# A change to a kernel

A Trainium2 kernel in Tile for eight cores. Each change is traced through the code before it is run; then its result is given, and at the end why.

## The inputs

From the reference program:

~~~python
kernel_name = 'mk_decoder_preln_d1_seqx_r4_b06325'
~~~

The reference program's inputs, by name, type and shape, before any split over the cores:

~~~text
x: bfloat16 [2, 512, 1024]
ctx_4096: bfloat16 [2, 1024, 1024]
L0_attn_Wq: bfloat16 [1024, 1024]
L0_attn_Wk: bfloat16 [1024, 1024]
L0_attn_Wv: bfloat16 [1024, 1024]
L0_attn_Wo: bfloat16 [1024, 1024]
L0_xattn_x1_scale: bfloat16 [1]
L0_xattn_x1_zp: bfloat16 [1]
L0_xattn_x2_scale: bfloat16 [1]
L0_xattn_x2_zp: bfloat16 [1]
L0_ffn_gate_w: bfloat16 [2752, 1024]
L0_ffn_up_w: bfloat16 [2752, 1024]
L0_ffn_down_w: bfloat16 [1024, 2752]
L0_ffn_gate_a: bfloat16 [16, 1024]
L0_ffn_gate_b: bfloat16 [2752, 16]
L0_ffn_up_a: bfloat16 [16, 1024]
L0_ffn_up_b: bfloat16 [2752, 16]
L0_ffn_down_a: bfloat16 [16, 2752]
L0_ffn_down_b: bfloat16 [1024, 16]
~~~

## The kernel

This version passes the check below.

~~~python
import math
import numpy as np
import concourse.bass as bass
import concourse.tile as tile
from concourse import mybir
from concourse.libnrt import ArmIdentity, get_dma_mask_from_physical
F32 = mybir.dt.float32
BF = mybir.dt.bfloat16
U8 = mybir.dt.uint8
ALU = mybir.AluOpType
ACTF = mybir.ActivationFunctionType
AX = mybir.AxisListType
GROUPS = [list(range(8))]
EPS = 1e-5
SHIFT = 34.0
LIMIT = 71.0
LOW = 16.0
SCALE = 1.0 / math.sqrt(32.0)
HT = [(128 * t, 128) for t in range(9)] + [(1152, 96), (1248, 128)]
ORDER = [*range(9), 10, 9]
def input_shard_spec():
    hg = ("core_b", "hbm")
    return {
        "x": ("core_a", None, None),
        "ctx_4096": ("core_a", None, None),
        "L0_attn_Wq": (hg, None),
        "L0_attn_Wk": (hg, None),
        "L0_attn_Wv": (hg, None),
        "L0_ffn_gate_w": ("hbm", None),
        "L0_ffn_up_w": ("hbm", None),
        "L0_ffn_down_w": (None, "hbm"),
        "L0_ffn_gate_b": ("hbm", None),
        "L0_ffn_up_b": ("hbm", None),
        "L0_ffn_down_a": (None, "hbm"),
    }
ARMS = 128
PHYSICAL = {ArmIdentity(k, n=ARMS).logical: k for k in range(ARMS)}
def _route(arm, rank):
    k = PHYSICAL[arm.logical - arm.logical % 8 + rank]
    return ArmIdentity(k, n=ARMS).pa, get_dma_mask_from_physical(int(arm), k)
def _tables():
    inv = 1.0 / 10000.0 ** (np.arange(0, 32, 2, dtype=np.float64) / 32)
    fr = np.arange(512, dtype=np.float64)[:, None] * inv[None, :]
    emb = np.concatenate([fr, fr], axis=-1)
    cos = np.tile(np.cos(emb).T, (4, 1)).astype(np.float32)
    sin = np.tile(np.sin(emb).T, (4, 1)).astype(np.float32)
    rotT = np.zeros((128, 128), np.float32)
    for h in range(4):
        for j in range(16):
            rotT[32 * h + 16 + j, 32 * h + j] = -1.0
            rotT[32 * h + j, 32 * h + 16 + j] = 1.0
    return (
        np.concatenate([cos, sin], axis=1).astype(mybir.dt.np(BF)),
        np.concatenate([rotT, np.eye(128, dtype=np.float32)], axis=1).astype(mybir.dt.np(BF)),
    )
def kernel(tc, ins, outs):
    nc = tc.nc
    out = outs[0]
    x, ctx = ins["x"], ins["ctx_4096"]
    cs_np, ri_np = _tables()
    cs_tab = nc.inline_tensor(cs_np, name="cs_tab")
    ri_tab = nc.inline_tensor(ri_np, name="ri_tab")
    ENG = mybir.EngineType
    with (
        tc.sbuf_pool(name="keep", bufs=1) as keep,
        tc.psum_pool(name="ps", bufs=2) as ps,
        tc.manual_schedule(engines={ENG.PE, ENG.Activation, ENG.SP, ENG.DVE}),
    ):
        pid_pe = nc.tensor.partition_id()
        woT = keep.tile([128, 8, 1024], BF, name="woT")
        cq = keep.tile([128, 8, 1024], BF, name="cq")
        gT = keep.tile([128, 8, 1376], BF, name="gT")
        uT = keep.tile([128, 8, 1376], BF, name="uT")
        dT = keep.tile([128, 11, 1024], BF, name="dT")
        aT = keep.tile([128, 8, 128], BF, name="aT")
        daT = keep.tile([128, 11, 128], BF, name="daT")
        bT = keep.tile([128, 1376], BF, name="bT")
        dbT = keep.tile([128, 1024], BF, name="dbT")
        ri = keep.tile([128, 256], BF, name="ri")
        rotT, ident = ri[:, 0:128], ri[:, 128:256]
        ones = keep.tile([128, 32], BF, name="ones")
        blk = keep.tile([128, 128], BF, name="blk")
        epst = keep.tile([128, 1], F32, name="epst")
        shift = keep.tile([128, 1], F32, name="shift")
        xown = keep.tile([128, 1024], BF, name="xown")
        qsc = keep.tile([128, 4], F32, name="qsc")
        qscb = keep.tile([128, 4], BF, name="qscb")
        att = tc.sbuf_pool(name="att", bufs=1)
        with (
            att as ap,
        ):
            tabs = ap.tile([128, 1024], BF, name="tabs")
            xr = ap.tile([128, 4, 1024], BF, name="xr")
            xnT = ap.tile([128, 8, 512], BF, name="xnT")
            wT = {n: ap.tile([128, 8, 256], BF, name="w" + n) for n in "qkv"}
            nc.scalar.preload_act_table_set("natural_log_exp_and_others")
            wz = keep.tile([128, 512], BF, name="wz")
            nc.vector.memset(wz[:], 0.0)
            pid_v = nc.vector.partition_id()
            def warm(n, w=[]):
                if n and not w:
                    w.append(ps.tile([128, 512], F32, name="av", bufs=1))
                for i in range(n):
                    nc.tensor.matmul(w[0][:], lhsT=wz[:, 0:128], rhs=wz[:], start=True, stop=True)
            warm(11)
            for t in range(4):
                nc.sync.dma_start(out=xr[:, t, :], in_=x[0, 128 * t : 128 * t + 128, :])
            nc.gpsimd.dma_start(out=ri[:], in_=ri_tab[:, :])
            for n, lo in (("q", 0), ("k", 0), ("t", 0), ("v", None), ("q", 128), ("k", 128)):
                if n == "t":
                    nc.sync.dma_start(out=tabs[:], in_=cs_tab[:, :])
                    continue
                w = ins["L0_attn_W" + n]
                if lo is None:
                    nc.sync.dma_start_transpose(out=wT[n][:], in_=w[:, :])
                else:
                    nc.sync.dma_start_transpose(
                        out=wT[n][:, :, lo : lo + 128], in_=w[lo : lo + 128, :]
                    )
            nc.vector.memset(ones[:], 1.0)
            nc.vector.memset(blk[:], 0.0)
            for r in range(4):
                nc.vector.memset(blk[32 * r : 32 * r + 32, 32 * r : 32 * r + 32], 1.0)
            nc.vector.memset(epst[:], EPS)
            nc.vector.memset(shift[:], -SHIFT)
            for i, n in enumerate(("x1_scale", "x1_zp", "x2_scale", "x2_zp")):
                nc.gpsimd.dma_start(
                    out=qscb[:, i : i + 1],
                    in_=ins["L0_xattn_" + n][None, :].broadcast_to([128, 1]),
                )
            gbn = keep.tile([128, 11, 128], BF, name="gbn")
            dbn = keep.tile([128, 8, 128], BF, name="dbn")
            send = keep.tile([128, 8, 2, 128], BF, name="send")
            nc.gpsimd.memset(send[:].bitcast(F32), 0.0)
            nc.gpsimd.memset(gbn[:].bitcast(F32), 0.0)
            nc.gpsimd.memset(dbn[:].bitcast(F32), 0.0)
            nc.gpsimd.memset(aT[:].bitcast(F32), 0.0)
            nc.gpsimd.memset(daT[:].bitcast(F32), 0.0)
            for t in range(4):
                nc.sync.dma_start(
                    out=cq[:, 2 * t : 2 * t + 2, :],
                    in_=ctx[0, 256 * t : 256 * t + 256, :].rearrange("(c p) f -> p c f", p=128),
                )
            pid_sp = nc.sync.partition_id()
            nc.sync.dma_start(out=xown[:], in_=x[0, bass.ds((pid_sp % 4) * 128, 128), :])
            nc.sync.dma_start_transpose(out=woT[:], in_=ins["L0_attn_Wo"][:, :])
            gw, uw, dw = (ins[f"L0_ffn_{n}_w"] for n in ("gate", "up", "down"))
            WCH = ((0, 384), (384, 768), (768, 1152), (1152, 1376))
            def load_gu(lo, hi):
                nc.sync.dma_start_transpose(out=gT[:, :, lo:hi], in_=gw[lo:hi, :])
                nc.sync.dma_start_transpose(out=uT[:, :, lo:hi], in_=uw[lo:hi, :])
            load_gu(*WCH[0])
            for off, n in ((0, "gate"), (32, "up")):
                b = ins[f"L0_ffn_{n}_b"]
                nc.gpsimd.dma_start(
                    out=gbn[:, 0:9, off : off + 16],
                    in_=b[0:1152, :].rearrange("(t p) r -> p t r", p=128),
                )
                nc.gpsimd.dma_start(out=gbn[0:96, 9, off : off + 16], in_=b[1152:1248, :])
                nc.gpsimd.dma_start(out=gbn[:, 10, off : off + 16], in_=b[1248:1376, :])
            nc.gpsimd.dma_start(
                out=dbn[:, :, 0:16], in_=ins["L0_ffn_down_b"].rearrange("(t p) r -> p t r", p=128)
            )
            cos, sin = tabs[:, 0:512], tabs[:, 512:1024]
            st = ap.tile([128, 4, 2, 6], F32, name="st")
            mv = ap.tile([128, 4, 2], F32, name="mv")
            rs = ap.tile([128, 4], F32, name="rs")
            qk = {}
            v = ap.tile([128, 4, 256], BF, name="v")
            junk = ap.tile([128, 1024], BF, name="junk")
            sm = ap.tile([128, 2], F32, name="sm")
            def stats1_act(t, i):
                nc.scalar.activation(
                    junk[:], xr[:, t, :], (ACTF.Identity, ACTF.Square)[i], accum_out=sm[:, i : i + 1]
                )
            def stats1_fin(t):
                nc.vector.tensor_scalar(mv[:, t, 0:1], sm[:, 0:1], 1.0 / 1024, None, op0=ALU.mult)
                nc.vector.tensor_tensor(sm[:, 0:1], mv[:, t, 0:1], mv[:, t, 0:1], op=ALU.mult)
                nc.vector.scalar_tensor_tensor(
                    mv[:, t, 1:2], sm[:, 1:2], 1.0 / 1024, sm[:, 0:1], op0=ALU.mult, op1=ALU.subtract
                )
                nc.vector.tensor_scalar(mv[:, t, 1:2], mv[:, t, 1:2], 0.0, None, op0=ALU.max)
            def rstd1(t):
                nc.scalar.activation(rs[:, t : t + 1], mv[:, t, 1:2], ACTF.Ln, bias=epst[:])
                nc.scalar.activation(rs[:, t : t + 1], rs[:, t : t + 1], ACTF.Exp, scale=-0.5)
            def stats1(t):
                for c in range(2):
                    nc.vector.bn_stats(st[:, t, c, :], xr[:, t, 512 * c : 512 * c + 512])
                nc.vector.bn_aggr(mv[:, t, :], st[:, t, :, :])
            xns = {}
            def normed(t):
                xns[t] = ap.tile([128, 1024], BF, name="xn", bufs=4)
                nc.vector.tensor_scalar(
                    xns[t][:], xr[:, t, :], mv[:, t, 0:1], rs[:, t : t + 1], op0=ALU.subtract, op1=ALU.mult
                )
            def flip(t, engines):
                tp = ps.tile([128, 8, 128], BF, name="tp", tag="a")
                for k in range(8):
                    nc.tensor.transpose(tp[:, k, :], xns[t][:, 128 * k : 128 * k + 128], ident)
                sl = slice(128 * t, 128 * t + 128)
                n = 8 // len(engines)
                for i, e in enumerate(engines):
                    kk = slice(n * i, n * i + n)
                    (nc.vector.tensor_copy if e == "v" else nc.scalar.copy)(xnT[:, kk, sl], tp[:, kk, :])
            qk0 = {n: ps.tile([128, 512], F32, name="qk0", tag="s") for n in "qk"}
            def proj0(t):
                for n in "qk":
                    for k in range(8):
                        nc.tensor.matmul(
                            qk0[n][:, 128 * t : 128 * t + 128], lhsT=wT[n][:, k, 0:128],
                            rhs=xnT[:, k, 128 * t : 128 * t + 128], start=(k == 0), stop=(k == 7),
                        )
            def rope(n, g, r, t1):
                t2 = ap.tile([128, 512], BF, name="t2", bufs=2)
                nc.vector.tensor_tensor(t2[:], r, sin, op=ALU.mult)
                o = ap.tile([128, 512], BF, name=f"o{n}{g}")
                nc.vector.tensor_tensor(o[:], t1[:], t2[:], op=ALU.add)
                qk[n, g] = o
            pq = {}
            def lazy(n, part):
                if n not in pq:
                    pq[n] = ps.tile([128, 512], F32, name="pqk", tag="a")
                p = pq[n]
                if part == "rot":
                    raw = ap.tile([128, 512], BF, name="raw", bufs=2)
                    nc.vector.tensor_copy(raw[:], p[:])
                    t1 = ap.tile([128, 512], BF, name="t1", bufs=2)
                    nc.vector.tensor_tensor(t1[:], p[:], cos, op=ALU.mult)
                    nc.tensor.matmul(p[:], lhsT=rotT, rhs=raw[:], start=True, stop=True)
                    rope(n, 1, p[:], t1)
                    return
                for k in range(*part):
                    nc.tensor.matmul(
                        p[:], lhsT=wT[n][:, k, 128:256], rhs=xnT[:, k, :], start=(k == 0), stop=(k == 7)
                    )
            def vproj(t, e=None):
                p = ps.tile([128, 256], F32, name="pv", tag="a")
                for k in range(8):
                    nc.tensor.matmul(
                        p[:], lhsT=xnT[:, k, 128 * t : 128 * t + 128], rhs=wT["v"][:, k, :],
                        start=(k == 0), stop=(k == 7),
                    )
                (nc.scalar.copy if e else nc.vector.tensor_copy)(v[:, t, :], p[:])
            stats1(0)
            stats1_act(1, 0)
            rstd1(0)
            stats1_act(1, 1)
            stats1(2)
            normed(0)
            rstd1(2)
            stats1(3)
            stats1_fin(1)
            rstd1(1)
            flip(0, "s")
            warm(8)
            normed(2)
            normed(1)
            rstd1(3)
            flip(2, "s")
            warm(2)
            normed(3)
            flip(1, "v")
            proj0(0)
            proj0(2)
            flip(3, "sv")
            proj0(1)
            proj0(3)
            r0 = {n: ps.tile([128, 512], F32, name="rot0", tag=t, bufs=1) for n, t in (("q", "av"), ("k", "den"))}
            raw0 = {}
            for n in "qk":
                raw0[n] = ap.tile([128, 512], BF, name="raw", bufs=2)
                nc.scalar.copy(raw0[n][:], qk0[n][:])
            t1 = {}
            for n in "qk":
                t1[n] = ap.tile([128, 512], BF, name="t1", bufs=2)
                nc.vector.tensor_tensor(t1[n][:], qk0[n][:], cos, op=ALU.mult)
                nc.tensor.matmul(r0[n][:], lhsT=rotT, rhs=raw0[n][:], start=True, stop=True)
            rope("q", 0, r0["q"][:], t1["q"])
            rope("k", 0, r0["k"][:], t1["k"])
            vproj(0, nc.scalar)
            vproj(1, nc.scalar)
            nc.vector.tensor_copy(qsc[:], qscb[:])
            inv = keep.tile([128, 2], F32, name="inv")
            nc.vector.reciprocal(inv[:, 0:1], qsc[:, 0:1])
            nc.vector.reciprocal(inv[:, 1:2], qsc[:, 2:3])
            nz = keep.tile([128, 2], F32, name="nz")
            nc.vector.tensor_scalar(nz[:, 0:1], qsc[:, 1:2], -1.0, None, op0=ALU.mult)
            nc.vector.tensor_scalar(nz[:, 1:2], qsc[:, 3:4], -1.0, None, op0=ALU.mult)
            ss = keep.tile([128, 1], F32, name="ss")
            nc.vector.tensor_tensor(ss[:], qsc[:, 0:1], qsc[:, 2:3], op=ALU.mult)
            es, acc = {}, {}
            def score(g, kc, half):
                if half == 0:
                    es[g, kc] = ap.tile([128, 4, 512], BF, name="es", bufs=3)
                s = ps.tile([128, 2, 512], F32, name="s", tag="s")
                for j in range(2):
                    h = 2 * half + j
                    nc.tensor.matmul(
                        s[:, j, :],
                        lhsT=qk["k", g][32 * h : 32 * h + 32, 128 * kc : 128 * kc + 128],
                        rhs=qk["q", g][32 * h : 32 * h + 32, :],
                        start=True, stop=True,
                    )
                nc.scalar.activation(
                    es[g, kc][:, 2 * half : 2 * half + 2, :], s[:], ACTF.Exp, scale=SCALE
                )
            def weigh(g, kc):
                if kc == 0:
                    acc[g] = (
                        ps.tile([128, 512], F32, name="av", bufs=1),
                        ps.tile([128, 512], F32, name="den", bufs=1),
                    )
                av, den = acc[g]
                for h in range(4):
                    nc.tensor.matmul(
                        av[32 * h : 32 * h + 32, :],
                        lhsT=v[:, kc, 128 * g + 32 * h : 128 * g + 32 * h + 32],
                        rhs=es[g, kc][:, h, :], start=(kc == 0), stop=(kc == 3),
                    )
                for h in range(4):
                    nc.tensor.matmul(
                        den[32 * h : 32 * h + 32, :], lhsT=ones[:, 0:32],
                        rhs=es[g, kc][:, h, :], start=(kc == 0), stop=(kc == 3),
                    )
                if kc == 3:
                    if g == 0:
                        rden, num = (ap.tile([128, 512], F32, name=n) for n in ("rden", "num"))
                        nc.vector.tensor_copy(rden[:], den[:])
                        nc.vector.tensor_copy(num[:], av[:])
                        acc[g] = num, rden
            def normalise(g):
                num, den = acc[g]
                if g == 0:
                    rden = den
                    nc.vector.reciprocal(rden[:], den[:])
                else:
                    rden = ap.tile([128, 512], F32, name="rden1")
                    nc.scalar.activation(rden[:], den[:], ACTF.Ln, scale=math.exp(-SHIFT))
                    nc.scalar.activation(rden[:], rden[:], ACTF.Exp, bias=shift[:], scale=-1.0)
                nc.vector.tensor_tensor(
                    send[:, bass.ds((pid_v // 4) * 4, 4), g, :],
                    num[:].rearrange("p (s t) -> p s t", s=4),
                    rden[:].rearrange("p (s t) -> p s t", s=4), op=ALU.mult,
                )
            def filler(n):
                w = ps.tile([128, 512], F32, name="fil", tag="a")
                for i in range(n):
                    nc.tensor.matmul(w[:], lhsT=wz[:, 0:128], rhs=wz[:], start=True, stop=True)
            steps = [(g, kc) for g in range(2) for kc in range(4)]
            n2 = ap.tile([128, 2, 2], F32, name="n2")
            sqs = {}
            def square(n, g):
                sqs[n, g] = ap.tile([128, 512], BF, name="sq", bufs=4)
                nc.vector.tensor_tensor(sqs[n, g][:], qk[n, g][:], qk[n, g][:], op=ALU.mult)
            def norms(n, g):
                p = ps.tile([128, 512], F32, name="nrm", tag="a")
                nc.tensor.matmul(p[:], lhsT=blk[:], rhs=sqs[n, g][:], start=True, stop=True)
                nc.vector.tensor_reduce(n2[:, "qk".index(n), g : g + 1], p[:], axis=AX.X, op=ALU.max)
            kb = ap.tile([128, 2], F32, name="kb")
            kb2 = ap.tile([128, 2], BF, name="kb2")
            def mean_k(g):
                nc.vector.tensor_reduce(kb[:, g : g + 1], qk["k", g][:], axis=AX.X, op=ALU.add)
                nc.vector.scalar_tensor_tensor(
                    kb2[:, g : g + 1], kb[:, g : g + 1], (LIMIT / LOW / 512) ** 2, kb[:, g : g + 1],
                    op0=ALU.mult, op1=ALU.mult,
                )
            unsafe = ap.tile([1, 1], mybir.dt.int32, name="unsafe")
            def verdict():
                p = ps.tile([128, 2], F32, name="pkb", tag="a")
                nc.tensor.matmul(p[:], lhsT=blk[:], rhs=kb2[:], start=True, stop=True)
                b2 = ap.tile([128, 4], F32, name="b2")
                nc.vector.tensor_tensor(b2[:, 0:2], n2[:, 0, :], n2[:, 1, :], op=ALU.mult)
                nc.vector.tensor_tensor(b2[:, 2:4], n2[:, 0, :], p[:], op=ALU.mult)
                ok = ap.tile([128, 4], BF, name="ok")
                nc.vector.tensor_scalar(ok[:], b2[:], (LIMIT / SCALE) ** 2, None, op0=ALU.is_le)
                p = ps.tile([32, 4], F32, name="cnt", tag="a")
                nc.tensor.matmul(p[:], lhsT=ones[:], rhs=ok[:], start=True, stop=True)
                c = ap.tile([1, 1], F32, name="cnt")
                nc.vector.tensor_reduce(c[:], p[0:1, :], axis=AX.X, op=ALU.add)
                nc.vector.tensor_scalar(unsafe[:], c[:], 512.0, None, op0=ALU.is_lt)
            fill = {
                0: [
                    lambda: mean_k(0), lambda: square("q", 0), lambda: square("k", 0),
                    lambda: vproj(2), lambda: lazy("q", (0, 4)),
                ],
                1: [lambda: lazy("q", (4, 8)), lambda: lazy("k", (0, 4))],
                2: [lambda: lazy("q", "rot"), lambda: lazy("k", (4, 8)), lambda: vproj(3)],
                3: [lambda: lazy("k", "rot"), lambda: square("q", 1), lambda: square("k", 1), lambda: norms("q", 0)],
                4: [lambda: norms("k", 0), lambda: norms("q", 1), lambda: mean_k(1)],
                5: [lambda: norms("k", 1), lambda: filler(1)],
                6: [lambda: verdict(), lambda: normalise(0), lambda: filler(1)],
            }
            for i, st_ in enumerate(steps):
                score(*st_, 0)
                score(*st_, 1)
                if i >= 1:
                    weigh(*steps[i - 1])
                for f in fill.get(i, ()):
                    f()
            ENGS = (ENG.PE, ENG.Activation, ENG.DVE)
            bad = nc.values_load(unsafe[0:1, 0:1], engines=ENGS, min_val=0, max_val=1)
            weigh(1, 3)
            normalise(1)
            for case in tc.Switch({e: bad for e in ENGS}, 2):
                if case == 0:
                    continue
                for g in range(2):
                    for h in range(4):
                        hs = slice(32 * h, 32 * h + 32)
                        for qt in range(4):
                            s = ps.tile([128, 512], F32, name="fs", tag="s")
                            nc.tensor.matmul(
                                s[:], lhsT=qk["q", g][hs, 128 * qt : 128 * qt + 128], rhs=qk["k", g][hs, :],
                                start=True, stop=True,
                            )
                            m = ap.tile([128, 2], F32, name="fm", bufs=2)
                            nc.vector.tensor_reduce(m[:, 0:1], s[:], axis=AX.X, op=ALU.max)
                            nc.vector.tensor_scalar(m[:, 0:1], m[:, 0:1], -SCALE, None, op0=ALU.mult)
                            e = ap.tile([128, 512], BF, name="fe", bufs=2)
                            nc.scalar.activation(
                                e[:], s[:], ACTF.Exp, bias=m[:, 0:1], scale=SCALE, accum_out=m[:, 1:2]
                            )
                            nc.vector.reciprocal(m[:, 1:2], m[:, 1:2])
                            nc.vector.tensor_scalar(e[:], e[:], m[:, 1:2], None, op0=ALU.mult)
                            p = ps.tile([128, 4, 128], BF, name="fp", tag="a")
                            for kc in range(4):
                                nc.tensor.transpose(p[:, kc, :], e[:, 128 * kc : 128 * kc + 128], ident)
                            eT = ap.tile([128, 4, 128], BF, name="feT", bufs=2)
                            nc.vector.tensor_copy(eT[:], p[:])
                            o = ps.tile([128, 128], F32, name="fo", tag="av", bufs=1)
                            for kc in range(4):
                                nc.tensor.matmul(
                                    o[hs, :], lhsT=v[:, kc, 128 * g + 32 * h : 128 * g + 32 * h + 32],
                                    rhs=eT[:, kc, :], start=(kc == 0), stop=(kc == 3),
                                )
                            nc.vector.tensor_copy(send[hs, bass.ds((pid_v // 4) * 4 + qt, 1), g, :], o[hs, :][:, None, :])
            for t in range(8):
                u = ap.tile([128, 1024], U8, name="cu", bufs=2)
                nc.gpsimd.tensor_scalar(u[:], cq[:, t, :], inv[:, 1:2], qsc[:, 3:4], op0=ALU.mult, op1=ALU.add)
                nc.gpsimd.tensor_scalar(cq[:, t, :], u[:], 1.0, nz[:, 1:2], op0=ALU.mult, op1=ALU.add)
        with (
            tc.sbuf_pool(name="mid", bufs=1) as mp,
        ):
            recv = keep.tile([128, 8, 256], BF, name="recv")
            with tc.collective(replica_groups=GROUPS, shared_outs=[recv[:]], sems=1) as cc:
                (sem,) = cc.sems
                n = cc.remote_dma_broadcast_einops(
                    recv[:], send[:].rearrange("p s g t -> p s (g t)"), remote_sem=sem,
                    rearrange="R p S f -> S p R f",
                )
                cc.wait_inc(sem, n, acquire=[recv[:]])
            wm = ps.tile([128, 512], F32, name="den", bufs=1)
            def warm2(n):
                for i in range(n):
                    nc.tensor.matmul(wm[:], lhsT=wz[:, 0:128], rhs=wz[:], start=True, stop=True)
            warm2(4)
            at = recv[:].rearrange("p r f -> p (r f)")
            nc.sync.dma_start_transpose(out=aT[:, :, 0:16], in_=ins["L0_ffn_gate_a"][:, :])
            nc.sync.dma_start_transpose(out=aT[:, :, 32:48], in_=ins["L0_ffn_up_a"][:, :])
            for ch in WCH[1:]:
                load_gu(*ch)
            tls = {n: mp.tile([128, 2, 128], BF, name="tl" + n) for n in "om"}
            for n in "om":
                nc.vector.memset(tls[n][:].bitcast(F32), 0.0)
            x1 = mp.tile([128, 1024], F32, name="x1")
            x2 = mp.tile([128, 1024], F32, name="x2")
            st2 = mp.tile([128, 2, 3, 6], F32, name="st2")
            mv2 = mp.tile([128, 2, 2], F32, name="mv2")
            rs2 = mp.tile([128, 2], F32, name="rs2")
            nm2 = mp.tile([128, 2], F32, name="nm2")
            def stat(i, c, src):
                nc.vector.bn_stats(st2[:, i, c, :], src)
            def norm(i, src):
                nc.vector.bn_aggr(mv2[:, i, :], st2[:, i, :, :])
                nc.scalar.activation(rs2[:, i : i + 1], mv2[:, i, 1:2], ACTF.Ln, bias=epst[:])
                nc.scalar.activation(rs2[:, i : i + 1], rs2[:, i : i + 1], ACTF.Exp, scale=-0.5)
                nc.vector.tensor_scalar(nm2[:, i : i + 1], mv2[:, i, 0:1], -1.0, None, op0=ALU.mult)
            CH = ((0, 512, "a"), (512, 256, "a"), (768, 256, "av"))
            xp = []
            for j, (lo, n, tag) in enumerate(CH):
                sl = slice(lo, lo + n)
                o = ps.tile([128, n], F32, name="pm", tag=tag, bufs=2 if tag == "a" else 1)
                xp.append(o)
                nc.tensor.matmul(o[:], lhsT=ident, rhs=xown[:, sl], start=True, stop=False)
                for k in range(8):
                    nc.tensor.matmul(
                        o[:], lhsT=at[:, bass.ds((pid_pe // 4) * 1024 + 128 * k, 128)], rhs=woT[:, k, sl],
                        start=False, stop=(k == 7),
                    )
                stat(0, j, o[:])
            norm(0, x1)
            warm2(14)
            q1 = mp.tile([128, 1024], BF, name="q1")
            rsi = mp.tile([128, 1], F32, name="rsi")
            nc.vector.tensor_tensor(rsi[:], rs2[:, 0:1], inv[:, 0:1], op=ALU.mult)
            bi = mp.tile([128, 1], F32, name="bi")
            nc.vector.scalar_tensor_tensor(
                bi[:], nm2[:, 0:1], rsi[:], qsc[:, 1:2], op0=ALU.mult, op1=ALU.add
            )
            f = mp.tile([128, 1024], U8, name="f")
            nc.vector.tensor_scalar(f[:, 0:512], xp[0][:], rsi[:], bi[:], op0=ALU.mult, op1=ALU.add)
            nc.scalar.activation(f[:, 512:768], xp[1][:], ACTF.Identity, bias=bi[:], scale=rsi[:])
            nc.scalar.activation(f[:, 768:1024], xp[2][:], ACTF.Identity, bias=bi[:], scale=rsi[:])
            nc.vector.tensor_scalar(q1[:, 0:512], f[:, 0:512], 1.0, nz[:, 0:1], op0=ALU.mult, op1=ALU.add)
            nc.vector.tensor_scalar(q1[:, 512:1024], f[:, 512:1024], 1.0, nz[:, 0:1], op0=ALU.mult, op1=ALU.add)
            def transposed(src, dst):
                for c in range(2):
                    p = ps.tile([128, 4, 128], BF, name="ptr", tag="s")
                    for k in range(4):
                        kk = 4 * c + k
                        nc.tensor.transpose(p[:, k, :], src[:, 128 * kk : 128 * kk + 128], ident)
                    if c == 0:
                        nc.vector.tensor_copy(dst[:, 0:4, :], p[:])
                    else:
                        nc.scalar.copy(dst[:, 4:8, :], p[:])
            q1T = mp.tile([128, 8, 128], BF, name="q1T")
            for (lo, n, _), p in zip(CH, xp):
                nc.scalar.copy(x1[:, lo : lo + n], p[:])
            transposed(q1, q1T)
            for j, (lo, n, tag) in enumerate(CH):
                sl = slice(lo, lo + n)
                o = ps.tile([128, n], F32, name="pm", tag=tag, bufs=2 if tag == "a" else 1)
                for k in range(8):
                    nc.tensor.matmul(o[:], lhsT=q1T[:, k, :], rhs=cq[:, k, sl], start=(k == 0), stop=(k == 7))
                nc.vector.scalar_tensor_tensor(x2[:, sl], o[:], ss[:], x1[:, sl], op0=ALU.mult, op1=ALU.add)
                stat(1, j, x2[:, sl])
            norm(1, x2)
            warm2(10)
            h = mp.tile([128, 1024], BF, name="h")
            nc.vector.tensor_tensor(bi[:], nm2[:, 1:2], rs2[:, 1:2], op=ALU.mult)
            nc.vector.tensor_scalar(
                h[:, 0:512], x2[:, 0:512], mv2[:, 1, 0:1], rs2[:, 1:2], op0=ALU.subtract, op1=ALU.mult
            )
            nc.scalar.activation(h[:, 512:1024], x2[:, 512:1024], ACTF.Identity, bias=bi[:], scale=rs2[:, 1:2])
            hT = mp.tile([128, 8, 128], BF, name="hT")
            transposed(h, hT)
            for t0, tag in ((0, "av"), (8, "den")):
                p = ps.tile([128, 8, 128], BF, name="pb", tag=tag, bufs=1)
                for t in range(t0, min(t0 + 8, 11)):
                    lo, n = HT[t]
                    nc.tensor.transpose(p[:, t - t0, 0:n], gbn[0:n, t, :], ident[0:n, 0:n])
                if t0 == 0:
                    nc.vector.tensor_copy(bT[:, 0:1024], p[:].rearrange("p t f -> p (t f)"))
                else:
                    nc.vector.tensor_copy(bT[:, 1024:1152], p[:, 0, :])
                    nc.vector.tensor_copy(bT[:, 1152:1248], p[:, 1, 0:96])
                    nc.vector.tensor_copy(bT[:, 1248:1376], p[:, 2, :])
            tc.keep_in_program_order(nc.scalar.preload_act_table(ACTF.Silu))
            hall = mp.tile([128, 8, 1024], BF, name="hall")
            with tc.collective(replica_groups=GROUPS, shared_outs=[hall[:]], sems=1) as cc:
                (sem,) = cc.sems
                n = cc.remote_dma_broadcast_einops(
                    hall[:], hT[:].rearrange("p k t -> p (k t)"), remote_sem=sem, repeat="R p f -> S p R f",
                )
                cc.wait_inc(sem, n, acquire=[hall[:]])
            nc.sync.dma_start_transpose(out=daT[:, 0:10, 0:16], in_=ins["L0_ffn_down_a"][:, 0:1280])
            nc.sync.dma_start_transpose(out=daT[:, 10:11, 0:16], in_=ins["L0_ffn_down_a"][:, 1248:1376])
            nc.sync.dma_start_transpose(out=dT[:, 0:10, :], in_=dw[:, 0:1280])
            nc.sync.dma_start_transpose(out=dT[:, 10:11, :], in_=dw[:, 1248:1376])
            pall = [mp.tile([128, 512], BF, name=f"pall{c}") for c in range(2)]
            yall = [mp.tile([128, 8, 256], BF, name=f"yall{c}") for c in range(4)]
            for y in yall:
                nc.gpsimd.memset(y[:].bitcast(F32), 0.0)
            def gate_up(hx, name, between=lambda: None):
                hid = mp.tile([128, 11, 128], BF, name="hid" + name)
                tp = ps.tile([128, 128], F32, name="tlp", tag="a")
                for k in range(8):
                    nc.tensor.matmul(tp[:], lhsT=aT[:, k, :], rhs=hx[:, k, :], start=(k == 0), stop=(k == 7))
                tl = tls[name]
                nc.vector.tensor_copy(tl[0:16, 0, :], tp[0:16, :])
                nc.vector.tensor_copy(tl[32:48, 1, :], tp[32:48, :])
                for t0 in range(0, 11, 4):
                    tiles = [HT[t] for t in ORDER[t0 : t0 + 4]]
                    gu = ps.tile([128, 2, 4, 128], F32, name="gu", tag="s")
                    gp, up = gu[:, 0], gu[:, 1]
                    for i, (lo, m) in enumerate(tiles):
                        for w, p, r0 in ((gT, gp, 0), (uT, up, 1)):
                            for k in range(8):
                                nc.tensor.matmul(
                                    p[0:m, i, :], lhsT=w[:, k, lo : lo + m], rhs=hx[:, k, :],
                                    start=(k == 0), stop=False,
                                )
                            nc.tensor.matmul(
                                p[0:m, i, :], lhsT=bT[:, lo : lo + m], rhs=tl[:, r0, :],
                                start=False, stop=True,
                            )
                    sg = mp.tile([128, 4, 128], F32, name="sg", bufs=2)
                    full = [(0, len(tiles), 128)] if t0 < 8 else [(0, 2, 128), (2, 3, 96)]
                    for a, b, m in full:
                        nc.scalar.activation(sg[0:m, a:b, :], gp[0:m, a:b, :], ACTF.Silu)
                        nc.vector.tensor_tensor(
                            hid[0:m, t0 + a : t0 + b, :], up[0:m, a:b, :], sg[0:m, a:b, :], op=ALU.mult
                        )
                    if t0 == 4:
                        between()
                return hid
            mate = (pid_v // 2) * 2 + (1 - (pid_v % 2))
            hT2 = mp.tile([128, 8, 128], BF, name="hT2")
            def pick_mate():
                nc.vector.tensor_copy(
                    hT2[:].rearrange("p k t -> p (k t)"),
                    hall[:].rearrange("p r f -> p (r f)")[:, bass.ds(mate * 1024, 1024)],
                )
            hid_o = gate_up(hT, "o", pick_mate)
            p = ps.tile([128, 8, 128], BF, name="pdb", tag="a")
            for t in range(8):
                nc.tensor.transpose(p[:, t, :], dbn[:, t, :], ident)
            nc.vector.tensor_copy(dbT[:], p[:].rearrange("p t f -> p (t f)"))
            hid_m = gate_up(hT2, "m")
            def down_lora(hid, name):
                tp = ps.tile([128, 128], F32, name="dlp", tag="a")
                for i, t in enumerate(ORDER):
                    m = HT[t][1]
                    nc.tensor.matmul(tp[:], lhsT=daT[0:m, t, :], rhs=hid[0:m, i, :], start=(i == 0), stop=(i == 10))
                dl = mp.tile([128, 128], BF, name="dl" + name)
                nc.vector.tensor_copy(dl[:], tp[:])
                return dl
            dn = [0]
            def down(hid, dl, width, done):
                for c in range(1024 // width):
                    sl = slice(width * c, width * c + width)
                    p = ps.tile([128, width], F32, name="pd", tag=("av", "den")[dn[0] % 2], bufs=1)
                    dn[0] += 1
                    for i, t in enumerate(ORDER):
                        m = HT[t][1]
                        nc.tensor.matmul(
                            p[:], lhsT=hid[0:m, i, :], rhs=dT[0:m, t, sl], start=(i == 0), stop=False,
                        )
                    nc.tensor.matmul(p[:], lhsT=dl[:], rhs=dbT[:, sl], start=False, stop=True)
                    done(c, sl, p)
            dl_o = down_lora(hid_o, "o")
            dl_m = down_lora(hid_m, "m")
            with tc.collective(
                replica_groups=GROUPS, shared_outs=[t[:] for t in pall + yall], sems=6
            ) as cc:
                def send_to(arm, rank, dst, src, sem):
                    pa, mask = _route(arm, rank)
                    cc.remote_dma(
                        dst, src, remote_sem=sem, pid=pa.pnc, routing_id=pa.rid, dma_engine_mask=mask
                    )
                    return mask.bit_count()
                def arrivals(arm, me, senders):
                    me = PHYSICAL[arm.logical - arm.logical % 8 + me]
                    return sum(
                        get_dma_mask_from_physical(PHYSICAL[arm.logical - arm.logical % 8 + r], me).bit_count()
                        for r in senders
                    )
                def mate_done(c, sl, p):
                    part = mp.tile([128, 512], BF, name=f"part{c}")
                    nc.scalar.copy(part[:], p[:])
                    for arm in tc.SwitchCoreId([ENG.Pool], n=ARMS):
                        r = arm.logical % 8
                        send_to(arm, r ^ 1, pall[c][:], part[:], cc.sems[c])
                        cc.wait_inc(cc.sems[c], arrivals(arm, r, [r ^ 1]), acquire=[pall[c][:]])
                down(hid_m, dl_m, 512, mate_done)
                def own_done(c, sl, p):
                    if c % 2 == 0:
                        m = slice(256 * c, 256 * c + 512)
                        nc.vector.tensor_tensor(
                            x2[:, m], x2[:, m], pall[c // 2][:], op=ALU.add,
                        )
                    nc.vector.tensor_tensor(yall[c][:, 0, :], p[:], x2[:, sl], op=ALU.add)
                    for arm in tc.SwitchCoreId([ENG.Pool], n=ARMS):
                        r = arm.logical % 8
                        if r:
                            send_to(arm, 0, yall[c][:, r, :], yall[c][:, 0, :], cc.sems[2 + c])
                        else:
                            cc.wait_inc(
                                cc.sems[2 + c], arrivals(arm, 0, range(1, 8)), acquire=[yall[c][:, 1:8, :]]
                            )
                    nc.sync.dma_start(
                        out=out.rearrange("b (s p) f -> p (b s) f", p=128)[:, :, sl], in_=yall[c][:]
                    )
                down(hid_o, dl_o, 256, own_done)
~~~

## The check

Each version is built for the chip and then run in the instruction-level simulator with its race detector on. The run must end, and the outputs must be finite and agree with the reference within bounds. A version can fail by a data race, a semaphore race, a deadlock, NaN or inf, wrong values, a read of memory that it has not written, or a refusal by the build. The simulator fills memory that was never written with NaN and refuses most reads of bytes that still belong to an earlier tile. Tile gives a tile its slot at its first write; tiles of one tag take their slots in the order in which the code first writes them, while other ready work may be reordered; a deadlock over slots is found when the kernel is built.

## Change 1, to the kernel above

~~~diff
--- before.py
+++ after.py
@@ -283,6 +283,8 @@
             inv = keep.tile([128, 2], F32, name="inv")
             nc.vector.reciprocal(inv[:, 0:1], qsc[:, 0:1])
             nc.vector.reciprocal(inv[:, 1:2], qsc[:, 2:3])
+            lninv = keep.tile([128, 1], F32, name="lninv")
+            nc.scalar.activation(lninv[:], inv[:, 0:1], ACTF.Ln)
             nz = keep.tile([128, 2], F32, name="nz")
             nc.vector.tensor_scalar(nz[:, 0:1], qsc[:, 1:2], -1.0, None, op0=ALU.mult)
             nc.vector.tensor_scalar(nz[:, 1:2], qsc[:, 3:4], -1.0, None, op0=ALU.mult)
@@ -311,37 +313,47 @@
                         ps.tile([128, 512], F32, name="den", bufs=1),
                     )
                 av, den = acc[g]
-                for h in range(4):
-                    nc.tensor.matmul(
-                        av[32 * h : 32 * h + 32, :],
-                        lhsT=v[:, kc, 128 * g + 32 * h : 128 * g + 32 * h + 32],
-                        rhs=es[g, kc][:, h, :], start=(kc == 0), stop=(kc == 3),
-                    )
-                for h in range(4):
-                    nc.tensor.matmul(
-                        den[32 * h : 32 * h + 32, :], lhsT=ones[:, 0:32],
-                        rhs=es[g, kc][:, h, :], start=(kc == 0), stop=(kc == 3),
-                    )
+                def values():
+                    for h in range(4):
+                        nc.tensor.matmul(
+                            av[32 * h : 32 * h + 32, :],
+                            lhsT=v[:, kc, 128 * g + 32 * h : 128 * g + 32 * h + 32],
+                            rhs=es[g, kc][:, h, :], start=(kc == 0), stop=(kc == 3),
+                        )
+                def sums():
+                    for h in range(4):
+                        nc.tensor.matmul(
+                            den[32 * h : 32 * h + 32, :], lhsT=ones[:, 0:32],
+                            rhs=es[g, kc][:, h, :], start=(kc == 0), stop=(kc == 3),
+                        )
+                for part in (sums, values) if (g, kc) == (1, 3) else (values, sums):
+                    part()
                 if kc == 3:
                     if g == 0:
                         rden, num = (ap.tile([128, 512], F32, name=n) for n in ("rden", "num"))
                         nc.vector.tensor_copy(rden[:], den[:])
                         nc.vector.tensor_copy(num[:], av[:])
                         acc[g] = num, rden
-            def normalise(g):
-                num, den = acc[g]
-                if g == 0:
-                    rden = den
-                    nc.vector.reciprocal(rden[:], den[:])
-                else:
-                    rden = ap.tile([128, 512], F32, name="rden1")
-                    nc.scalar.activation(rden[:], den[:], ACTF.Ln, scale=math.exp(-SHIFT))
-                    nc.scalar.activation(rden[:], rden[:], ACTF.Exp, bias=shift[:], scale=-1.0)
+            def ship(g, num, rden, s0, n):
+                sl = slice(128 * s0, 128 * (s0 + n))
                 nc.vector.tensor_tensor(
-                    send[:, bass.ds((pid_v // 4) * 4, 4), g, :],
-                    num[:].rearrange("p (s t) -> p s t", s=4),
-                    rden[:].rearrange("p (s t) -> p s t", s=4), op=ALU.mult,
-                )
+                    send[:, bass.ds((pid_v // 4) * 4 + s0, n), g, :],
+                    num[:, sl].rearrange("p (s t) -> p s t", s=n),
+                    rden[:, sl].rearrange("p (s t) -> p s t", s=n), op=ALU.mult,
+                )
+            def invert0():
+                nc.vector.reciprocal(acc[0][1][:], acc[0][1][:])
+            def finish():
+                num, den = acc[1]
+                rden = ap.tile([128, 512], F32, name="rden1")
+                weigh(1, 3)
+                nc.scalar.activation(rden[:], den[:], ACTF.Ln, scale=math.exp(-SHIFT))
+                for c in range(2):
+                    sl = slice(256 * c, 256 * c + 256)
+                    nc.scalar.activation(rden[:, sl], rden[:, sl], ACTF.Exp, bias=shift[:], scale=-1.0)
+                ship(0, *acc[0], 0, 4)
+                for c in range(2):
+                    ship(1, num, rden, 2 * c, 2)
             def filler(n):
                 w = ps.tile([128, 512], F32, name="fil", tag="a")
                 for i in range(n):
@@ -388,7 +400,7 @@
                 3: [lambda: lazy("k", "rot"), lambda: square("q", 1), lambda: square("k", 1), lambda: norms("q", 0)],
                 4: [lambda: norms("k", 0), lambda: norms("q", 1), lambda: mean_k(1)],
                 5: [lambda: norms("k", 1), lambda: filler(1)],
-                6: [lambda: verdict(), lambda: normalise(0), lambda: filler(1)],
+                6: [lambda: verdict(), invert0, lambda: filler(1)],
             }
             for i, st_ in enumerate(steps):
                 score(*st_, 0)
@@ -399,10 +411,9 @@
                     f()
             ENGS = (ENG.PE, ENG.Activation, ENG.DVE)
             bad = nc.values_load(unsafe[0:1, 0:1], engines=ENGS, min_val=0, max_val=1)
-            weigh(1, 3)
-            normalise(1)
             for case in tc.Switch({e: bad for e in ENGS}, 2):
                 if case == 0:
+                    finish()
                     continue
                 for g in range(2):
                     for h in range(4):
@@ -427,7 +438,7 @@
                                 nc.tensor.transpose(p[:, kc, :], e[:, 128 * kc : 128 * kc + 128], ident)
                             eT = ap.tile([128, 4, 128], BF, name="feT", bufs=2)
                             nc.vector.tensor_copy(eT[:], p[:])
-                            o = ps.tile([128, 128], F32, name="fo", tag="av", bufs=1)
+                            o = ps.tile([128, 128], F32, name="fo", tag="a")
                             for kc in range(4):
                                 nc.tensor.matmul(
                                     o[hs, :], lhsT=v[:, kc, 128 * g + 32 * h : 128 * g + 32 * h + 32],
@@ -454,6 +465,16 @@
                 for i in range(n):
                     nc.tensor.matmul(wm[:], lhsT=wz[:, 0:128], rhs=wz[:], start=True, stop=True)
             warm2(4)
+            pb = ps.tile([128, 16, 128], BF, name="pb", tag="s")
+            pdb = ps.tile([128, 8, 128], BF, name="pdb", tag="s")
+            for t, (lo, n) in enumerate(HT):
+                nc.tensor.transpose(pb[:, t, 0:n], gbn[0:n, t, :], ident[0:n, 0:n])
+            for t in range(8):
+                nc.tensor.transpose(pdb[:, t, :], dbn[:, t, :], ident)
+            nc.scalar.copy(bT[:, 0:1152], pb[:, 0:9, :].rearrange("p t f -> p (t f)"))
+            nc.scalar.copy(bT[:, 1152:1248], pb[:, 9, 0:96])
+            nc.scalar.copy(bT[:, 1248:1376], pb[:, 10, :])
+            nc.scalar.copy(dbT[:], pdb[:].rearrange("p t f -> p (t f)"))
             at = recv[:].rearrange("p r f -> p (r f)")
             nc.sync.dma_start_transpose(out=aT[:, :, 0:16], in_=ins["L0_ffn_gate_a"][:, :])
             nc.sync.dma_start_transpose(out=aT[:, :, 32:48], in_=ins["L0_ffn_up_a"][:, :])
@@ -470,39 +491,42 @@
             nm2 = mp.tile([128, 2], F32, name="nm2")
             def stat(i, c, src):
                 nc.vector.bn_stats(st2[:, i, c, :], src)
-            def norm(i, src):
+            bi = mp.tile([128, 2], F32, name="bi")
+            def norm(i, scale, bias):
                 nc.vector.bn_aggr(mv2[:, i, :], st2[:, i, :, :])
                 nc.scalar.activation(rs2[:, i : i + 1], mv2[:, i, 1:2], ACTF.Ln, bias=epst[:])
-                nc.scalar.activation(rs2[:, i : i + 1], rs2[:, i : i + 1], ACTF.Exp, scale=-0.5)
                 nc.vector.tensor_scalar(nm2[:, i : i + 1], mv2[:, i, 0:1], -1.0, None, op0=ALU.mult)
-            CH = ((0, 512, "a"), (512, 256, "a"), (768, 256, "av"))
+                nc.scalar.activation(rs2[:, i : i + 1], rs2[:, i : i + 1], ACTF.Exp, scale=-0.5, bias=scale)
+                nc.scalar.activation(
+                    bi[:, i : i + 1], nm2[:, i : i + 1], ACTF.Identity, scale=rs2[:, i : i + 1], bias=bias
+                )
+            CH = ((0, 384, "a"), (384, 384, "a"), (768, 256, "av"))
             xp = []
             for j, (lo, n, tag) in enumerate(CH):
                 sl = slice(lo, lo + n)
                 o = ps.tile([128, n], F32, name="pm", tag=tag, bufs=2 if tag == "a" else 1)
                 xp.append(o)
                 nc.tensor.matmul(o[:], lhsT=ident, rhs=xown[:, sl], start=True, stop=False)
+            for j, (lo, n, tag) in enumerate(CH):
+                sl, o = slice(lo, lo + n), xp[j]
                 for k in range(8):
                     nc.tensor.matmul(
                         o[:], lhsT=at[:, bass.ds((pid_pe // 4) * 1024 + 128 * k, 128)], rhs=woT[:, k, sl],
                         start=False, stop=(k == 7),
                     )
                 stat(0, j, o[:])
-            norm(0, x1)
-            warm2(14)
+            norm(0, lninv[:], qsc[:, 1:2])
+            warm2(12)
             q1 = mp.tile([128, 1024], BF, name="q1")
-            rsi = mp.tile([128, 1], F32, name="rsi")
-            nc.vector.tensor_tensor(rsi[:], rs2[:, 0:1], inv[:, 0:1], op=ALU.mult)
-            bi = mp.tile([128, 1], F32, name="bi")
-            nc.vector.scalar_tensor_tensor(
-                bi[:], nm2[:, 0:1], rsi[:], qsc[:, 1:2], op0=ALU.mult, op1=ALU.add
-            )
             f = mp.tile([128, 1024], U8, name="f")
-            nc.vector.tensor_scalar(f[:, 0:512], xp[0][:], rsi[:], bi[:], op0=ALU.mult, op1=ALU.add)
-            nc.scalar.activation(f[:, 512:768], xp[1][:], ACTF.Identity, bias=bi[:], scale=rsi[:])
-            nc.scalar.activation(f[:, 768:1024], xp[2][:], ACTF.Identity, bias=bi[:], scale=rsi[:])
-            nc.vector.tensor_scalar(q1[:, 0:512], f[:, 0:512], 1.0, nz[:, 0:1], op0=ALU.mult, op1=ALU.add)
-            nc.vector.tensor_scalar(q1[:, 512:1024], f[:, 512:1024], 1.0, nz[:, 0:1], op0=ALU.mult, op1=ALU.add)
+            cols = [slice(lo, lo + n) for lo, n, _ in CH]
+            rsi, zero = rs2[:, 0:1], nz[:, 0:1]
+            nc.vector.tensor_scalar(f[:, cols[0]], xp[0][:], rsi, bi[:, 0:1], op0=ALU.mult, op1=ALU.add)
+            for c in (1, 2):
+                nc.scalar.activation(f[:, cols[c]], xp[c][:], ACTF.Identity, bias=bi[:, 0:1], scale=rsi)
+            nc.scalar.activation(q1[:, cols[1]], f[:, cols[1]], ACTF.Identity, bias=zero)
+            for c in (0, 2):
+                nc.vector.tensor_scalar(q1[:, cols[c]], f[:, cols[c]], 1.0, zero, op0=ALU.mult, op1=ALU.add)
             def transposed(src, dst):
                 for c in range(2):
                     p = ps.tile([128, 4, 128], BF, name="ptr", tag="s")
@@ -524,27 +548,16 @@
                     nc.tensor.matmul(o[:], lhsT=q1T[:, k, :], rhs=cq[:, k, sl], start=(k == 0), stop=(k == 7))
                 nc.vector.scalar_tensor_tensor(x2[:, sl], o[:], ss[:], x1[:, sl], op0=ALU.mult, op1=ALU.add)
                 stat(1, j, x2[:, sl])
-            norm(1, x2)
-            warm2(10)
+            norm(1, 0.0, 0.0)
+            warm2(9)
             h = mp.tile([128, 1024], BF, name="h")
-            nc.vector.tensor_tensor(bi[:], nm2[:, 1:2], rs2[:, 1:2], op=ALU.mult)
-            nc.vector.tensor_scalar(
-                h[:, 0:512], x2[:, 0:512], mv2[:, 1, 0:1], rs2[:, 1:2], op0=ALU.subtract, op1=ALU.mult
-            )
-            nc.scalar.activation(h[:, 512:1024], x2[:, 512:1024], ACTF.Identity, bias=bi[:], scale=rs2[:, 1:2])
+            for lo, hi in ((0, 512), (512, 640)):
+                nc.vector.tensor_scalar(
+                    h[:, lo:hi], x2[:, lo:hi], mv2[:, 1, 0:1], rs2[:, 1:2], op0=ALU.subtract, op1=ALU.mult
+                )
+            nc.scalar.activation(h[:, 640:1024], x2[:, 640:1024], ACTF.Identity, bias=bi[:, 1:2], scale=rs2[:, 1:2])
             hT = mp.tile([128, 8, 128], BF, name="hT")
             transposed(h, hT)
-            for t0, tag in ((0, "av"), (8, "den")):
-                p = ps.tile([128, 8, 128], BF, name="pb", tag=tag, bufs=1)
-                for t in range(t0, min(t0 + 8, 11)):
-                    lo, n = HT[t]
-                    nc.tensor.transpose(p[:, t - t0, 0:n], gbn[0:n, t, :], ident[0:n, 0:n])
-                if t0 == 0:
-                    nc.vector.tensor_copy(bT[:, 0:1024], p[:].rearrange("p t f -> p (t f)"))
-                else:
-                    nc.vector.tensor_copy(bT[:, 1024:1152], p[:, 0, :])
-                    nc.vector.tensor_copy(bT[:, 1152:1248], p[:, 1, 0:96])
-                    nc.vector.tensor_copy(bT[:, 1248:1376], p[:, 2, :])
             tc.keep_in_program_order(nc.scalar.preload_act_table(ACTF.Silu))
             hall = mp.tile([128, 8, 1024], BF, name="hall")
             with tc.collective(replica_groups=GROUPS, shared_outs=[hall[:]], sems=1) as cc:
@@ -602,10 +615,6 @@
                     hall[:].rearrange("p r f -> p (r f)")[:, bass.ds(mate * 1024, 1024)],
                 )
             hid_o = gate_up(hT, "o", pick_mate)
-            p = ps.tile([128, 8, 128], BF, name="pdb", tag="a")
-            for t in range(8):
-                nc.tensor.transpose(p[:, t, :], dbn[:, t, :], ident)
-            nc.vector.tensor_copy(dbT[:], p[:].rearrange("p t f -> p (t f)"))
             hid_m = gate_up(hT2, "m")
             def down_lora(hid, name):
                 tp = ps.tile([128, 128], F32, name="dlp", tag="a")
@@ -616,18 +625,17 @@
                 nc.vector.tensor_copy(dl[:], tp[:])
                 return dl
             dn = [0]
-            def down(hid, dl, width, done):
-                for c in range(1024 // width):
-                    sl = slice(width * c, width * c + width)
-                    p = ps.tile([128, width], F32, name="pd", tag=("av", "den")[dn[0] % 2], bufs=1)
-                    dn[0] += 1
-                    for i, t in enumerate(ORDER):
-                        m = HT[t][1]
-                        nc.tensor.matmul(
-                            p[:], lhsT=hid[0:m, i, :], rhs=dT[0:m, t, sl], start=(i == 0), stop=False,
-                        )
-                    nc.tensor.matmul(p[:], lhsT=dl[:], rhs=dbT[:, sl], start=False, stop=True)
-                    done(c, sl, p)
+            def down(hid, dl, width, c, done):
+                sl = slice(width * c, width * c + width)
+                p = ps.tile([128, width], F32, name="pd", tag=("av", "den")[dn[0] % 2], bufs=1)
+                dn[0] += 1
+                for i, t in enumerate(ORDER):
+                    m = HT[t][1]
+                    nc.tensor.matmul(
+                        p[:], lhsT=hid[0:m, i, :], rhs=dT[0:m, t, sl], start=(i == 0), stop=False,
+                    )
+                nc.tensor.matmul(p[:], lhsT=dl[:], rhs=dbT[:, sl], start=False, stop=True)
+                done(c, sl, p)
             dl_o = down_lora(hid_o, "o")
             dl_m = down_lora(hid_m, "m")
             with tc.collective(
@@ -652,7 +660,6 @@
                         r = arm.logical % 8
                         send_to(arm, r ^ 1, pall[c][:], part[:], cc.sems[c])
                         cc.wait_inc(cc.sems[c], arrivals(arm, r, [r ^ 1]), acquire=[pall[c][:]])
-                down(hid_m, dl_m, 512, mate_done)
                 def own_done(c, sl, p):
                     if c % 2 == 0:
                         m = slice(256 * c, 256 * c + 512)
@@ -671,4 +678,7 @@
                     nc.sync.dma_start(
                         out=out.rearrange("b (s p) f -> p (b s) f", p=128)[:, :, sl], in_=yall[c][:]
                     )
-                down(hid_o, dl_o, 256, own_done)
+                for c in range(2):
+                    down(hid_m, dl_m, 512, c, mate_done)
+                    down(hid_o, dl_o, 256, 2 * c, own_done)
+                    down(hid_o, dl_o, 256, 2 * c + 1, own_done)
~~~

### Trace

1. The diff, in order.
 - `lninv`: a new [128,1] F32 `keep` tile and an ACT `Ln` of `inv[:, 0:1]`.
 - `weigh`: split into `values`/`sums`; `sums` goes first for (1,3).
 - `normalise` becomes `ship`, `invert0` and `finish`. `finish` touches `av`, `den`, `rden1` and `send`, and runs in Switch case 0. Fallback `fo` moves from tag `av` to tag `a`.
 - `pb` (two banks) and `pdb` (one bank) move to tag `s` after `warm2(4)`, evacuated by ACT.
 - `norm` takes `scale` and `bias`, and `bi` becomes [128,2]. `CH` is 384/384/256, and identity matmuls are hoisted.
 - `f`/`q1`/`h` column splits change; warm counts change.
 - `down` does one chunk per call, and mate and own chunks interleave.

2. `lninv`. Its source is `nc.vector.reciprocal(inv[:, 0:1], qsc[:, 0:1])`, just above, after `tensor_copy(qsc[:], qscb[:])` and the gpsimd DMA into `qscb`. Could ACT and DVE wait on each other here? DVE's earlier work is `rope`, which needs the rotation matmuls, and those need `raw0` copies earlier on ACT. No edge returns to this `Ln`. A non-positive scale would give a bad logarithm; the printed lines do not show the value, but it is a quantisation step that the code inverts, so positive is the natural reading.

3. `weigh`. The closures use `kc`, `g`, `av`, `den` and are called at once, so nothing binds late. For (1,3), `sums` writes `den` with stop, then `values` writes `av`. They are separate tiles of separate tags, so separate banks, and the order cannot disturb either accumulation. The groups begin at kc=0 with start=True and continue without it.

4. Does `finish` see the right tiles? `num, den = acc[1]` runs before `weigh(1, 3)`. `acc[1]` was set at kc=0, in loop trip i=5, and only g=0 reassigns it, so `num` is `av` and `den` is `den`. `es[1,3]` was written by `score` in trip 7; with `bufs=3`, (1,1), (1,2) and (1,3) hold the three slots and nothing follows.
 - `Ln` reads all 512 columns of `den`; two `Exp` write halves 0:256 and 256:512 in place.
 - `ship(1, num, rden, 0, 2)` reads columns 0:256 into `send` slots base+0..1; `ship(1, ..., 2, 2)` reads 256:512 into base+2..3.
 - `ship(0, *acc[0], 0, 4)` expands to num, rden. `rden` was inverted in place by `invert0` in trip 6, after trip 4 ran `weigh(0,3)` and copied `den`.
 - The vector product has one PSUM input and one SBUF input, within the Trainium skill's PSUM rule of at most one PSUM tensor input.

5. The other arm. When `bad` is 1, neither `ship` runs, but the fallback loops g=0..1, h=0..3, qt=0..3 and writes every 32-partition strip of four slots for both g. `send` is complete on either path.
 Could the fallback wait for a slot that nobody frees? `av` and `den` of `acc[1]` are still live in the Switch, since `finish` reads them. `fo` asking for tag `av` would now be dangerous, but the diff has `o = ps.tile([128, 128], F32, name="fo", tag="a")`. Tag `a` alternates `fp`, `fo`; `fp` is freed by `tensor_copy(eT[:], p[:])` before `fo` is read out, and `fo` by the copy into `send`. Two slots suffice.

6. After the Switch, `wm` takes `den` and `xp[2]` takes `av`. Their predecessors' last accessors are in case 0, so the releases must take effect after the Switch on both paths. How the builder places a release whose accessor is in an arm is not printed. The Switch is scheduled as a unit, and `wm` and `xp` are written after it, so no instruction of the arm waits on them.

7. PSUM size. Tag `s`: the score tile is 2·512·4 = 4096 bytes, `pb` is 16·128·2 = 4096 bytes, `pdb` 2048. Two slots make four banks, tag `a` two, `av` and `den` one each: eight, unchanged.
 Does any read of `pb` touch unwritten bytes? t=0..8 fill 128 columns each, t=9 fills 96, t=10 fills 128. The copies read `pb[:, 0:9, :]`, `pb[:, 9, 0:96]`, `pb[:, 10, :]`. Destination widths are 1152, 96 and 128, totalling 1376. The first copy crosses from bank 0 into bank 1; the Trainium skill's advanced details page says trn2 reads several banks with one instruction. Each transpose output lies in one bank, at t·256 bytes, with an even element count. `pdb` is filled by eight 128-column transposes. All closed.
 The sources `gbn`, `dbn` are memset and loaded early through tiles Tile tracks.

8. `norm(0, lninv[:], qsc[:, 1:2])`. `rs2` = exp(-0.5·ln(var+eps) + ln(1/s)) = rstd/s, the old `rsi`. `bi[:,0]` = nm2·rs2 + zp, the old `bi`. Is the unscaled `rs2[:,0]` still read anywhere? `x1` copies raw `xp`; `h` reads column 1 only. For i=1 the biases are 0.0: `rs2` = rstd, `bi` = -mean·rstd, as before. `nm2` is written by DVE before the ACT `Identity`, and Tile orders it. Any rounding difference may flip an occasional u8 step, which is small.

9. `CH`. Columns 0:384, 384:768, 768:1024 cover 1024. The largest tile is 1536 bytes, under one bank. Hoisting opens three accumulation groups at once, which would be harmful in a shared bank: the Trainium skill's PSUM page says a second `first_mm` clears the bank's bits. Here `xp[0]` and `xp[1]` occupy the two slots of `a` and `xp[2]` that of `av`, so three banks. The groups stay independent.
 `f` is written on `cols[0..2]`; `q1` reads 1 on ACT, 0 and 2 on DVE. `h` is covered by 0:512, 512:640, 640:1024. The second `pm` tiles of tag `a` wait for the first ones' readers, `stat`, `f` and the `x1` copies, all issued earlier, so no cycle appears.

10. Interleaved `down`. The `pd` sequence is m0 `av`, o0 `den`, o1 `av`, m1 `den`, o2 `av`, o3 `den`. m1 needs o0's add into `yall[0]`, which follows the add of `pall[0]` on DVE, which needs the mate's m0. Every rank sends m0 first on Pool, so that is satisfied.
 Could rank 0 hold up its mate? Rank 0's Pool order is send part0, wait pall0, wait yall0 and yall1 from ranks 1..7, send part1. Those seven ranks need only first-half partials for yall0 and yall1 and send without waiting for rank 0's part1. Rank 1 then waits for part1 before yall2, and rank 0 sends it before waiting for yall2. No cycle.
 Semaphores: mate c uses `sems[0..1]`, own c=0..3 uses `sems[2..5]`; each is waited once with the same counts. The x2 slices at c=0 and 2 are 0:512 and 512:1024, matching `pall[0]`, `pall[1]`. `dbT` is written long before.

11. No definite fault was found. The riskiest new access is the `av`/`den` lifetime across the Switch, closed in the fallback by `tag="a"` on `fo`; what remains is the builder's handling of releases from one arm and the sign of the scale. The forecast is a pass.

Verdict before the run: it passes the check (chance of passing: 83 in 100).

### Result

The version passed the check.

## Why change 1 passed

A near version deadlocked:

~~~text
concourse.bass_interp.DeadlockException: Deadlock detected!
Tile fo_681 (needed by I-682, InstMatmult from kernel.py::443) is waiting for a slot of tag 'av' of pool 'ps' (bufs=1); all of that tag's slots are held by av_573.
If the tiles on a line above must be live at the same time, raise bufs= for their tag or give some of them another tag.
Core 0, ins I-683, InstMatmult from kernel.py::443 deadlocked waiting for instruction I-682, InstMatmult from kernel.py::443 to start in instruction I-683
Core 0, ins I-684, InstMatmult from kernel.py::443 deadlocked waiting for instruction I-683, InstMatmult from kernel.py::443 to start in instruction I-684
[cut]
~~~

From that version to this one:

~~~diff
--- before.py
+++ after.py
@@ -439,5 +439,5 @@
                             eT = ap.tile([128, 4, 128], BF, name="feT", bufs=2)
                             nc.vector.tensor_copy(eT[:], p[:])
-                            o = ps.tile([128, 128], F32, name="fo", tag="av", bufs=1)
+                            o = ps.tile([128, 128], F32, name="fo", tag="a")
                             for kc in range(4):
                                 nc.tensor.matmul(
~~~

The place where it could most easily have broken is the PSUM tag `av`, which has one slot. The change moves the last use of `av` into the Switch: `finish()` runs under `if case == 0:`, and only there do `weigh(1, 3)` write `av` and `ship(1, num, rden, 2 * c, 2)` read it. In the kernel before the change, `weigh(1, 3)` and `normalise(1)` stood ahead of the Switch. The tile was therefore finished before the fallback asked for the slot, and `fo` could share tag `av`.

Now the tile is still live when the other arm is built. The near version keeps `tag="av", bufs=1` on `fo`, and its message says so: `fo_681` waits for a slot of tag 'av', and all are held by `av_573`. The one differing line, `o = ps.tile([128, 128], F32, name="fo", tag="a")`, puts `fo` on a tag with two slots. There it alternates with `fp`, and each is freed by its own copy out, `eT` or `send`.

The rule comes from the message: tiles live together need more slots or different tags. That the release comes only after both arms is likely, since its placement is not printed.

On a chip. No chip run of this version is shown, and a pass in the simulator leaves that open.

The trace in hindsight. Step 5 decided it: it found `av` and `den` live across the Switch and named the tag of `fo` as the line that closes this, which the near version's message confirms.

Step 10 is false in "Rank 0's Pool order is send part0, wait pall0, wait yall0 and yall1". Here `cc.wait_inc` without `block_collective=True` executes nothing and itself holds no engine; later accesses to the acquired buffers wait. Its conclusion of no cycle stands.

Step 6 rested on unprinted release handling; the pass settles that `wm` and `xp[2]` get their slots in this build. Step 2 guessed a positive scale; the pass settles this for the test's inputs only. A negative scale is not run.

To carry over. When the last use of a single-slot PSUM tile moves into one arm of a Switch, check whether another arm asks for the same tag, since the tile can still hold the slot there.
